# A change to a kernel

A Trainium2 kernel in raw Bass. Each change is traced through the code before it is run; then its result is given, and at the end why.

## The inputs

From the reference program:

~~~python
kernel_name = 'mk_conv_seq_d1_conv_nchw256_r2_31b3e3'
_drawn_inputs = setup_inputs
def setup_inputs(seed: int=0):
    np.random.seed(seed)
    _w = jnp.asarray
    def _rec_inputs():
        import jax
        import jax.numpy as jnp
        _gk = jax.random.key(seed)
        x = 7.22e-05 + 1 * jax.random.normal(jax.random.fold_in(_gk, 1), (8, 128, 32, 32), jnp.float32)
        return x
    x = _rec_inputs()
    def _L0_conv_setup():
        import jax, jax.numpy as jnp
        import numpy as np
        BN_EPS = 1e-05
        key = jax.random.key(seed)
        ks = jax.random.split(key, 8)
        B, C, H, W = (8, 128, 32, 32)
        Ci = 64
        s_in = 1.0 / np.sqrt(C)
        s_int = 1.0 / np.sqrt(Ci)
        return {'x': jax.random.normal(ks[0], (B, C, H, W), jnp.float32), 'w_g': jax.random.normal(ks[1], (Ci, C), jnp.float32) * s_in, 'b_g': jnp.zeros((Ci,), jnp.float32), 'w_theta': jax.random.normal(ks[2], (Ci, C), jnp.float32) * s_in, 'b_theta': jnp.zeros((Ci,), jnp.float32), 'w_phi': jax.random.normal(ks[3], (Ci, C), jnp.float32) * s_in, 'b_phi': jnp.zeros((Ci,), jnp.float32), 'w_out': jax.random.normal(ks[4], (C, Ci), jnp.float32) * s_int, 'b_out': jnp.zeros((C,), jnp.float32), 'bn_gamma': jnp.ones((C,), jnp.float32), 'bn_beta': jnp.zeros((C,), jnp.float32), 'bn_mean': jnp.zeros((C,), jnp.float32), 'bn_var': jnp.ones((C,), jnp.float32)}
    _L0_conv_all = _L0_conv_setup()
    _L0_conv_in = {k: v for k, v in _L0_conv_all.items() if k in ('w_g', 'b_g', 'w_theta', 'b_theta', 'w_phi', 'b_phi', 'w_out', 'b_out', 'bn_gamma', 'bn_beta', 'bn_mean', 'bn_var')}
    del _L0_conv_all
    return {'x': x, 'L0_conv_w_g': _L0_conv_in['w_g'], 'L0_conv_b_g': _L0_conv_in['b_g'], 'L0_conv_w_theta': _L0_conv_in['w_theta'], 'L0_conv_b_theta': _L0_conv_in['b_theta'], 'L0_conv_w_phi': _L0_conv_in['w_phi'], 'L0_conv_b_phi': _L0_conv_in['b_phi'], 'L0_conv_w_out': _L0_conv_in['w_out'], 'L0_conv_b_out': _L0_conv_in['b_out'], 'L0_conv_bn_gamma': _L0_conv_in['bn_gamma'], 'L0_conv_bn_beta': _L0_conv_in['bn_beta'], 'L0_conv_bn_mean': _L0_conv_in['bn_mean'], 'L0_conv_bn_var': _L0_conv_in['bn_var']}
def setup_inputs(seed=0):
    import zlib
    import numpy as np
    out = dict(_drawn_inputs(seed))
    spreads = {'L0_conv_b_g': (0.0, 0.1),
     'L0_conv_b_theta': (0.0, 0.1),
     'L0_conv_b_phi': (0.0, 0.1),
     'L0_conv_b_out': (0.0, 0.1),
     'L0_conv_bn_gamma': (1.0, 0.2),
     'L0_conv_bn_beta': (0.0, 0.1),
     'L0_conv_bn_mean': (0.0, 0.1),
     'L0_conv_bn_var': (1.0, 0.2)}
    factors = {}
    for name, (base, spread) in spreads.items():
        noise = np.random.default_rng([zlib.crc32(name.encode()), seed]).standard_normal(out[name].shape)
        drawn = base * np.exp(spread * noise) if base else spread * noise
        out[name] = jnp.asarray(drawn.astype(out[name].dtype))
    for name, factor in factors.items():
        out[name] = (out[name] * factor).astype(out[name].dtype)
    return out
~~~

## The kernel

This version passes the check below. Parts that the changes do not touch are left out, as marked.

~~~python
def build_nonlocal_attention(nc, x, w_tp_t, w_g_t, w_out_t, channel_vectors, out):
    import math
    from contextlib import ExitStack
    import concourse.bass as bass
    from concourse import mybir
    F32 = mybir.dt.float32
    F32R = mybir.dt.float32r
    F16 = mybir.dt.float16
    ALU = mybir.AluOpType
    ACT = mybir.ActivationFunctionType
    AX = mybir.AxisListType
    B, C, H, W = x.shape
    N = H * W
    CI = w_g_t.shape[1]
    P = 128
    BANK = 512
    EPS = 1e-5
    PROB_SCALE = 2.0 ** 15
    G_TOP = 2.0 ** 14
    G_LEAST = 1e-30
    MT = N // P
    TILES = B * MT
    HALF_TILES = BANK // P
    HALVES = TILES // HALF_TILES
    PER_IMAGE = N // BANK
    STEPS = 2 * MT
    LAG = 4
    STACKS = 6
    PROB_RING = 4
    WARM_UP = 6
    BY_DMA = (1,)
    BY_PE = tuple(slot for slot in range(HALF_TILES) if slot not in BY_DMA)
    MOVED = 16 * len(BY_DMA)
    LOG_SCALE = math.log(PROB_SCALE)
    LAST_HALF = TILES - HALF_TILES
    LAST_PIECES = (slice(0, BANK - P), slice(BANK - P, BANK))
# ... lines 37 to 40 left out
    with ExitStack() as ctx:
        def sbuf(name, shape, dt):
            return ctx.enter_context(nc.sbuf_tensor(name, shape, dt))
        def psum(name, shape, dt=F32):
            return ctx.enter_context(nc.psum_tensor(name, shape, dt))
        def sem(name):
            return ctx.enter_context(nc.semaphore(name))
# ... lines 48 to 57 left out
        BIAS_TP, BIAS_TT, BIAS_PP, B_OUT, GAMMA, BETA, MEAN, VAR = (vec[:, i:i + 1] for i in range(8))
        VAR_EPS, STD, RSTD, INV, MEAN_INV, BETA_SHIFT, BIAS_SUM, SHIFT = (bn[:, i:i + 1] for i in range(8))
# ... lines 60 to 62 left out
        qk = sbuf("qk", [P, N], F32)
        hi = sbuf("hi", [P, N], F32R)
        lo = sbuf("lo", [P, N], F32R)
# ... lines 66 to 73 left out
        g_peak_all = sbuf("g_peak_all", [P, 2], F32)
        g_unit = sbuf("g_unit", [P, 2], F32)
        g_factor = sbuf("g_factor", [P, 2], F32)
        y_unit = sbuf("y_unit", [P, 2], F32)
        resid = [sbuf(f"resid{i}", [P, N], F32) for i in range(2)]
        probs = [sbuf(f"probs{i}", [P, N], F32) for i in range(PROB_RING)]
        neg_max = sbuf("neg_max", [P, STEPS], F32)
        row_sum = sbuf("row_sum", [P, STEPS], F32)
        inv_sum = sbuf("inv_sum", [P, STEPS], F32)
        pt_hi = [sbuf(f"pt_hi{i}", [P, MT, BANK], F16) for i in range(2)]
        pt_lo = [sbuf(f"pt_lo{i}", [P, MT, BANK], F16) for i in range(2)]
        y_norm = sbuf("y_norm", [P, BANK], F32)
        inv_row = [nc.dram_tensor(f"inv_row{i}", (BANK,), F32).ap() for i in range(2)]
        p_hi = [[sbuf(f"p_hi{i}{s}", [P, N], F16) for s in BY_DMA] for i in range(2)]
        p_lo = [[sbuf(f"p_lo{i}{s}", [P, N], F16) for s in BY_DMA] for i in range(2)]
        inv_all = [sbuf(f"inv_all{i}", [P, BANK], F32) for i in range(2)]
        ps_scores = [psum(f"ps_scores{i}", [P, N]) for i in range(2)]
        ps_flip = [psum(f"ps_flip{i}", [P, BANK]) for i in range(2)]
        ps_y = psum("ps_y", [P, BANK])
        ps_misc = psum("ps_misc", [P, BANK])
# ... lines 94 to 102 left out
        stacked = [sem(f"stacked{i}") for i in range(2)]
# ... lines 104 to 118 left out
        proj_ready = sem("proj_ready")
        proj_out = sem("proj_out")
        hi_ready = sem("hi_ready")
        lo_ready = sem("lo_ready")
        g_ready = sem("g_ready")
        g_channels_out = sem("g_channels_out")
        g_flipped = sem("g_flipped")
        g_out = sem("g_out")
        g_peak_ready = sem("g_peak_ready")
        g_peak_spread = sem("g_peak_spread")
        g_peak_read = sem("g_peak_read")
# ... lines 130 to 134 left out
        resid_ready = sem("resid_ready")
# ... lines 136 to 141 left out
        y_ready = sem("y_ready")
# ... lines 143 to 146 left out
        p_hi_ready = sem("p_hi_ready")
        p_lo_ready = sem("p_lo_ready")
        hi_moved = [sem(f"hi_moved{i}") for i in range(2)]
        lo_moved = [sem(f"lo_moved{i}") for i in range(2)]
        inv_spread = [sem(f"inv_spread{i}") for i in range(2)]
        probs_scaled = sem("probs_scaled")
        y_unit_ready = sem("y_unit_ready")
        y_scaled = sem("y_scaled")
        conv_ready = sem("conv_ready")
        result_ready = sem("result_ready")
        block = ctx.enter_context(nc.Block())
        def tile_at(it, k):
            return it * STEPS + k
        def half_at(it, k):
            return it * (STEPS // HALF_TILES) + k // HALF_TILES
        def image_at(it, k):
            return it * (STEPS // MT) + k // MT
        def exists(index, count):
            return not isinstance(index, int) or 0 <= index < count
        def wait(eng, semaphore, value):
            if not isinstance(value, int) or value > 0:
                eng.wait_ge(semaphore, value)
        def tile_is(it, k, t):
            return isinstance(it, int) and tile_at(it, k) == t
        def in_last_half(t):
            return isinstance(t, int) and t >= LAST_HALF
        def by_dma(it, k):
            return k % HALF_TILES in BY_DMA and not in_last_half(tile_at(it, k))
        def flip_at(it, k):
            if in_last_half(tile_at(it, k)):
                return LAST_HALF // HALF_TILES * len(BY_PE) + tile_at(it, k) - LAST_HALF
            before = sum(slot < k % HALF_TILES for slot in BY_PE)
            return it * (STEPS // HALF_TILES * len(BY_PE)) + k // HALF_TILES * len(BY_PE) + before
        def move_at(it, k):
            before = sum(slot < k % HALF_TILES for slot in BY_DMA)
            return it * (STEPS // HALF_TILES * len(BY_DMA)) + k // HALF_TILES * len(BY_DMA) + before
        def moved_by(it, k):
            return it * (STEPS // HALF_TILES // 2 * MOVED) + (k // HALF_TILES // 2 + 1) * MOVED
        def ring_of(k):
            return k // HALF_TILES % 2
        def is_first(image):
            return isinstance(image, int) and image == 0
        def run_steps(eng, step, head=MT):
            turns = (TILES - head - MT) // STEPS
            for k in range(head):
                step(0, k)
            with eng.Fori(0, turns) as it:
                for k in range(head, head + STEPS):
                    step(it, k)
            for k in range(head, TILES - turns * STEPS + LAG):
                step(turns, k)
        @block.sync
        def _(sp):
            def load_x(b, r):
                for c in range(PER_IMAGE):
                    cols = slice(c * BANK, (c + 1) * BANK)
                    src = x_v[:, b, cols] if isinstance(b, int) else x_v[:, bass.ds(b, 1), cols]
                    sp.dma_start(x_in[r][:, cols], src).then_inc(x_arrived[r][c], 16)
# ... lines 205 to 209 left out
            def store(it, k):
                h = half_at(it, k)
                if not exists(h, HALVES):
                    return
                part = (k // HALF_TILES) % PER_IMAGE
                ring = (k // MT) % 2
                sp.wait_ge(result_ready, h + 1)
                cols = slice(part * BANK, (part + 1) * BANK)
                dst = out_v[:, image_at(it, k), cols] if isinstance(h, int) else \
                    out_v[:, bass.ds(image_at(it, k), 1), cols]
                sp.dma_start(dst, resid[ring][:, cols]).then_inc(stored[ring], 16)
            def restack(target, to, source, start, r):
                sp.dma_start(target[to:to + CI, :].bitcast(F32),
                             source[start:start + CI, :].bitcast(F32)).then_inc(stacked[r], 16)
            def turn_hi(t):
                if not by_dma(0, t):
                    return
                ring, slot = ring_of(t), t % HALF_TILES
                wait(sp, y_ready, t // HALF_TILES - 1)
                sp.wait_ge(p_hi_ready, move_at(0, t) + 1)
                sp.dma_start_transpose(pt_hi[ring][:, :, slot * P:(slot + 1) * P],
                                       p_hi[ring][BY_DMA.index(slot)][:, :]).then_inc(hi_moved[ring], 16)
            def turn_lo(t):
                if t < 0 or not by_dma(0, t):
                    return
                ring, slot = ring_of(t), t % HALF_TILES
                sp.wait_ge(p_lo_ready, move_at(0, t) + 1)
                sp.dma_start_transpose(pt_lo[ring][:, :, slot * P:(slot + 1) * P],
                                       p_lo[ring][BY_DMA.index(slot)][:, :]).then_inc(lo_moved[ring], 16)
            def inv_to_row(h):
                if not 0 <= h < HALVES - 1:
                    return
                at = h * HALF_TILES % STEPS
                sp.wait_ge(inv_sum_ready, h + 1)
                wait(sp, inv_spread[h % 2], 16 * (h // 2))
                sp.dma_start(inv_row[h % 2].rearrange("(p t) -> p t", p=P),
                             inv_sum[:, at:at + HALF_TILES]).then_inc(inv_in_row, 16)
            def inv_to_all(h):
                if not 0 <= h < HALVES - 1:
                    return
                sp.wait_ge(inv_in_row, 16 * (h + 1))
                wait(sp, y_scaled, h - 1)
                sp.dma_start(inv_all[h % 2][:, :],
                             inv_row[h % 2].unsqueeze(0).to_broadcast([P, BANK])).then_inc(inv_spread[h % 2], 16)
            def image(it, k):
                b, r = image_at(it, k), (k // MT) % 2
                inv_to_row(2 * b - 1)
                store(it, k - 2 * MT + HALF_TILES)
                if exists(b + 2, B):
                    sp.wait_ge(g_ready, b + 1)
                    sp.wait_ge(resid_ready, b + 1)
                    load_x(b + 2, r)
                turn_hi(MT * b + BY_DMA[0])
                inv_to_all(2 * b - 1)
                turn_lo(MT * b + BY_DMA[0])
                if exists(b + 1, B):
                    sp.wait_ge(hi_ready, b + 1)
                    restack(theta_hl[1 - r], 0, hi, 0, 1 - r)
                    restack(phi_hh[1 - r], 0, hi, CI, 1 - r)
                    restack(phi_hh[1 - r], CI, hi, CI, 1 - r)
                store(it, k - MT)
                inv_to_row(2 * b)
                if exists(b + 1, B):
                    sp.wait_ge(lo_ready, 2 * b + 2)
                    restack(theta_hl[1 - r], CI, lo, 0, 1 - r)
                    restack(phi_ll[1 - r], 0, lo, CI, 1 - r)
                    restack(phi_ll[1 - r], CI, lo, CI, 1 - r)
                inv_to_all(2 * b)
                turn_hi(MT * b + HALF_TILES + BY_DMA[0])
                turn_lo(MT * b + HALF_TILES + BY_DMA[0])
            for it in range(B // 2):
                image(it, 0)
                image(it, MT)
# ... lines 283 to 291 left out
        def _(pool):
# ... lines 293 to 297 left out
            def hold(semaphore, value):
                if not isinstance(value, int):
                    pool.reg_mov(level, value)
                    pool.wait_ge(ident_ready, 1)
                    pool.wait_ge(semaphore, level)
                elif value > 0:
                    pool.wait_ge(semaphore, value)
            def step(it, k):
                b, j, r = image_at(it, k), k % MT, k // MT % 2
                t = tile_at(it, k - 1)
                if in_last_half(t) and t < TILES:
                    p = probs[(k - 1) % PROB_RING]
                    at = (k - 1) % STEPS
                    hold(inv_sum_ready, HALVES - 1 + t - LAST_HALF + 1)
                    nc.gpsimd.tensor_scalar(out=p[:, :], in0=p[:, :], scalar1=inv_sum[:, at:at + 1],
                                            scalar2=1.0, op0=ALU.mult, op1=ALU.mult).then_inc(probs_scaled, 1)
                if exists(t, TILES) and by_dma(it, k - 1):
                    ring, n = ring_of(k - 1), BY_DMA.index((k - 1) % HALF_TILES)
                    p, high, low = probs[(k - 1) % PROB_RING], p_hi[ring][n], p_lo[ring][n]
                    hold(probs_ready, t + 1)
                    hold(hi_moved[ring], moved_by(it, k - 1) - MOVED)
                    nc.gpsimd.tensor_scalar(out=high[:, :], in0=p[:, :], scalar1=1.0, scalar2=0.0,
                                            op0=ALU.mult, op1=ALU.add).then_inc(p_hi_ready, 1)
                    hold(p_hi_ready, move_at(it, k - 1) + 1)
                    hold(lo_moved[ring], moved_by(it, k - 1) - MOVED)
                    nc.gpsimd.tensor_tensor(low[:, :], p[:, :], high[:, :],
                                            ALU.subtract).then_inc(p_lo_ready, 1)
                if j == 0 and exists(b, B) and not is_first(b):
                    hold(g_factor_ready, b + 1)
                    nc.gpsimd.tensor_scalar(out=g_parts[r][:, :, 0:CI], in0=g_raw[:, :, :],
                                            scalar1=g_factor[:, r:r + 1], scalar2=1.0,
                                            op0=ALU.mult, op1=ALU.mult).then_inc(g_hi_ready, 1)
                    nc.gpsimd.tensor_scalar(out=g_scaled[:, :, :], in0=g_raw[:, :, :],
                                            scalar1=g_factor[:, r:r + 1], scalar2=1.0,
                                            op0=ALU.mult, op1=ALU.mult).then_inc(g_scaled_ready, 1)
                if j == 1 and exists(b, B) and not is_first(b):
                    hold(g_hi_ready, b + 1)
                    hold(g_scaled_ready, b)
                    nc.gpsimd.tensor_tensor(g_parts[r][:, :, CI:2 * CI], g_scaled[:, :, :],
                                            g_parts[r][:, :, 0:CI], ALU.subtract).then_inc(g_split, 1)
                if j == 2 and exists(b + 1, B):
                    hold(proj_out, 2 * b + 2)
                    if not is_first(b):
                        hold(stacked[r], it * 16 * STACKS + 16 * STACKS * ((k // MT + 1) // 2))
                    nc.gpsimd.tensor_scalar(out=hi[:, :], in0=qk[:, :], scalar1=1.0, scalar2=0.0,
                                            op0=ALU.mult, op1=ALU.add).then_inc(hi_ready, 1)
                if j in (3, 4) and exists(b + 1, B):
                    cols = slice((j - 3) * BANK, (j - 2) * BANK)
                    hold(hi_ready, b + 1)
                    nc.gpsimd.tensor_tensor(lo[:, cols], qk[:, cols], hi[:, cols].bitcast(F32),
                                            ALU.subtract).then_inc(lo_ready, 1)
                if j == 5 and exists(b + 2, B):
                    hold(g_ready, b + 2)
                    split_x(it * 16 + 16 * (k // STEPS + 2), r, 0)
                    split_x(b + 2, r, 1)
                if j == 7 and exists(b + 2, B):
                    split_x(b + 2, r, 2)
                if j == 1 and exists(b, B):
                    hold(shift_ready, 1)
                    for c in range(PER_IMAGE):
                        hold(x_arrived[r][c], it * 16 + 16 * (k // STEPS + 1))
                    hold(stored[r], it * 16 * PER_IMAGE + 16 * PER_IMAGE * (k // STEPS))
                    nc.gpsimd.tensor_scalar(out=resid[r][:, :], in0=x_in[r][:, :], scalar1=SHIFT, scalar2=1.0,
                                            op0=ALU.add, op1=ALU.mult).then_inc(resid_ready, 1)
            def split_x(count, r, part):
                if part == 0:
                    for c in range(PER_IMAGE):
                        hold(x_arrived[r][c], count)
                    nc.gpsimd.tensor_scalar(out=x_hi[:, :], in0=x_in[r][:, :], scalar1=1.0, scalar2=0.0,
                                            op0=ALU.mult, op1=ALU.add).then_inc(x_hi_ready, 1)
                else:
                    cols = slice((part - 1) * BANK, part * BANK)
                    hold(x_hi_ready, count)
                    nc.gpsimd.tensor_tensor(x_lo[:, cols], x_in[r][:, cols], x_hi[:, cols].bitcast(F32),
                                            ALU.subtract).then_inc(x_lo_ready, 1)
# ... lines 373 to 384 left out
        def _(act):
            def evacuate_g(b, source, target):
                wait(act, g_split, b)
                nc.scalar.activation(target, source, ACT.Copy).then_inc(g_out, 1)
            def scale_y(h, r, source, cols):
                act.wait_ge(y_ready, h + 1)
                nc.scalar.activation(y_norm[:, cols], source, ACT.Copy,
                                     scale=y_unit[:, r:r + 1]).then_inc(y_scaled, 1)
# ... lines 393 to 405 left out
            def step(it, k):
                image, j = image_at(it, k), k % MT
                if j in (1, 2) and exists(image + 1, B):
                    c = j - 1
                    act.wait_ge(proj_ready, 2 * image + c + 1)
                    wait(act, lo_ready, 2 * image)
                    nc.scalar.activation(qk[:, c * BANK:(c + 1) * BANK], ps_misc[:, :], ACT.Identity,
                                         bias=BIAS_TP).then_inc(proj_out, 1)
                if j == 4 and exists(image + 1, B):
                    act.wait_ge(g_ready, image + 2)
                    nc.scalar.activation(g_channels[:, :], ps_misc[:, :], ACT.Copy).then_inc(g_channels_out, 1)
                if j == 5 and exists(image + 1, B):
                    act.wait_ge(g_flipped, image + 1)
                    evacuate_g(image + 1, ps_misc[:, :].rearrange("p (a c i) -> p a c i", c=PER_IMAGE, i=CI),
                               g_raw[:, :, :].rearrange("p (c a) i -> p a c i", c=PER_IMAGE))
# ... lines 421 to 446 left out
        def _(dve):
# ... lines 448 to 466 left out
            def peak_of_g(b, r):
                dve.wait_ge(g_out, b + 1)
                wait(dve, g_peak_spread, b - 1)
                nc.vector.tensor_reduce(out=g_peak[:, r:r + 1], in_=g_raw[:, :, :], op=ALU.max, axis=AX.XY,
                                        apply_absolute_value=True).then_inc(g_peak_ready, 1)
            def row_maximum(it, k):
                top = neg_max[:, k % STEPS:k % STEPS + 1]
                dve.wait_ge(scores_ready, tile_at(it, k) + 1)
                nc.vector.tensor_reduce(
                    out=top, in_=ps_scores[k % 2][:, :], op=ALU.max, axis=AX.X,
                    negate=True).then_inc(row_max_ready if by_dma(it, k) else max_ready, 1)
                if by_dma(it, k):
                    dve.wait_ge(row_max_ready, move_at(it, k) + 1)
                    nc.vector.tensor_scalar(out=top, in0=top, scalar1=LOG_SCALE, scalar2=None,
                                            op0=ALU.add).then_inc(max_ready, 1)
            def add_residual(h, target, source):
                dve.wait_ge(conv_ready, h + 1)
                nc.vector.scalar_tensor_tensor(out=target, in0=source, scalar=INV, in1=target,
                                               op0=ALU.mult, op1=ALU.add).then_inc(result_ready, 1)
            def scale_y(h, half, r, image, spread):
                dve.wait_ge(y_unit_ready, image + 1)
                dve.wait_ge(inv_spread[half], spread)
                dve.wait_ge(y_ready, h + 1)
                nc.vector.scalar_tensor_tensor(
                    out=y_norm[:, :].rearrange("c (t p) -> c t p", p=P),
                    in0=ps_y[:, :].rearrange("c (t p) -> c t p", p=P), scalar=y_unit[:, r:r + 1],
                    in1=inv_all[half][:, :].rearrange("c (p t) -> c t p", t=HALF_TILES),
                    op0=ALU.mult, op1=ALU.mult).then_inc(y_scaled, 1)
            row_maximum(0, 0)
            dve.wait_ge(g_bias_ready, 1)
            nc.vector.tensor_tensor(BIAS_SUM, ps_flip[1][:, 0:1], B_OUT, ALU.add).then_inc(bn_step, 1)
# ... lines 498 to 500 left out
            def step(it, k):
                image, j = image_at(it, k), k % MT
                t = tile_at(it, k - 1)
                if exists(t, TILES) and ((k - 1) % HALF_TILES == HALF_TILES - 1 or in_last_half(t)):
# ... lines 505 to 509 left out
                    else:
                        nc.vector.reciprocal(inv_sum[:, cols], row_sum[:, cols]).then_inc(inv_raw_ready, 1)
                        dve.wait_ge(inv_raw_ready, half_at(it, k - 1) + 1)
                        moved = inv_sum[:, cols.start + BY_DMA[0]:cols.start + BY_DMA[-1] + 1:2]
                        nc.vector.tensor_scalar(out=moved, in0=moved, scalar1=PROB_SCALE, scalar2=None,
                                                op0=ALU.mult).then_inc(inv_sum_ready, 1)
                h = half_at(it, k - 10)
                if j % HALF_TILES == 2 and exists(h, HALVES - 2):
                    scale_y(h, (k - 10) // HALF_TILES % 2, (k - 10) // MT % 2, image_at(it, k - 10),
                            it * (8 * STEPS // HALF_TILES) + 16 * ((k - 10) // MT + 1))
                if tile_is(it, k, TILES + 1):
                    scale_y(HALVES - 2, 0, 1, B - 1, 8 * HALVES)
                h = half_at(it, k - 11)
                if j % HALF_TILES == 3 and exists(h, HALVES - 2):
                    ring, part = (k - 11) // MT % 2, (k - 11) // HALF_TILES % PER_IMAGE
                    dve.wait_ge(resid_ready, image_at(it, k - 11) + 1)
                    add_residual(h, resid[ring][:, part * BANK:(part + 1) * BANK], ps_misc[:, :])
                if tile_is(it, k, 1):
                    peak_of_g(0, 0)
                if j == 6 and exists(image + 1, B):
                    peak_of_g(image + 1, (k // MT + 1) % 2)
                if j == (2 if is_first(image) else 0) and exists(image, B):
                    r = k // MT % 2
                    dve.wait_ge(g_peak_spread, image + 1)
                    spread = ps_y if is_first(image) else ps_misc
                    nc.vector.tensor_reduce(out=g_peak_all[:, r:r + 1], in_=spread[:, 0:P], op=ALU.max,
                                            axis=AX.X).then_inc(g_peak_read, 1)
                    dve.wait_ge(g_peak_read, image + 1)
                    nc.vector.tensor_scalar(out=g_unit[:, r:r + 1], in0=g_peak_all[:, r:r + 1],
# ... lines 539 to 566 left out
                t = tile_at(it, k + 1)
                if exists(t, TILES):
                    row_maximum(it, k + 1)
            run_steps(dve, step)
            dve.wait_ge(resid_ready, B)
            add_residual(HALVES - 2, resid[1][:, 0:BANK], ps_misc[:, :])
            add_residual(HALVES - 1, resid[1][:, BANK:N - P], ps_scores[1][:, 0:BANK - P])
            add_residual(HALVES, resid[1][:, N - P:N], ps_scores[0][:, BANK:BANK + P])
        @block.tensor
        def _(pe):
            def first_g(tiles):
                for m in tiles:
                    last = nc.tensor.matmul(ps_flip[0][:, m * CI:(m + 1) * CI], x_in[0][:, m * P:(m + 1) * P],
                                            wg[:, :], start=True, stop=True)
                return last
# ... lines 582 to 594 left out
            def spread_peak(b, r, target):
                pe.wait_ge(g_peak_ready, b + 1)
                nc.tensor.transpose(target, g_peak[:, r:r + 1].to_broadcast([P, P]),
                                    ident[:, :]).then_inc(g_peak_spread, 1)
            def sum_high(ring, r, target, to, cols):
                for m in range(MT):
                    nc.tensor.matmul(target[:, to], g_parts[r][:, m, :], pt_hi[ring][:, m, cols],
                                     start=(m == 0), stop=False, skip_group_check=True)
            def sum_low(ring, r, target, to, cols):
                for m in range(MT):
                    side = m % 2
                    last = nc.tensor.matmul(target[side * CI:(side + 1) * CI, to], g_parts[r][:, m, 0:CI],
                                            pt_lo[ring][:, m, cols], start=False, stop=(m >= MT - 2),
                                            skip_group_check=True)
                last.then_inc(y_ready, 1)
            def convolve(h, target, cols):
                pe.wait_ge(y_scaled, h + 1)
                nc.tensor.matmul(target, wout[:, 0:C], y_norm[:, cols],
                                 start=True, stop=True).then_inc(conv_ready, 1)
# ... lines 614 to 629 left out
            def step(it, k):
# ... lines 631 to 653 left out
                if j in (0, 1) and more:
                    if j == 0:
                        if isinstance(image, int) and image == 0:
                            pe.wait_ge(w_lo_ready, 1)
                        pe.wait_ge(x_lo_ready, 2 * image + 1)
                        if not is_first(image):
                            pe.wait_ge(g_peak_read, image + 1)
                    else:
                        pe.wait_ge(x_lo_ready, 2 * image + 2)
                        pe.wait_ge(proj_out, 2 * image + 1)
                    cols = slice(j * BANK, (j + 1) * BANK)
                    for n, (w, xs) in enumerate(((w_tp_hi, x_hi), (w_tp_lo, x_hi), (w_tp_hi, x_lo))):
                        last = nc.tensor.matmul(ps_misc[:, :], w[:, :], xs[:, cols],
                                                start=(n == 0), stop=(n == 2))
                    last.then_inc(proj_ready, 1)
                h = half_at(it, k - 10)
                if j % HALF_TILES == 2 and exists(h, HALVES - 2):
                    if more:
                        pe.wait_ge(*((proj_out, 2 * image + 2) if j == 2 else (g_out, image + 2)))
                    else:
                        wait(pe, result_ready, h)
                    convolve(h, ps_misc[:, :], slice(0, BANK))
                if j == 3 and more:
                    wait(pe, proj_out, 2 * image + 2)
                    wait(pe, result_ready, 2 * image - 1)
                    for c in range(PER_IMAGE):
                        last = nc.tensor.matmul(ps_misc[c * CI:(c + 1) * CI, :], wg[:, :],
                                                x_in[(k // MT + 1) % 2][:, c * BANK:(c + 1) * BANK],
                                                start=True, stop=True, skip_group_check=True)
                    last.then_inc(g_ready, 1)
                if j == 4 and more:
                    pe.wait_ge(g_channels_out, image + 1)
                    for a in range(HALF_TILES):
                        last = nc.tensor.transpose(ps_misc[:, a * P:(a + 1) * P],
# ... lines 688 to 690 left out
                if exists(h, HALVES - 2):
                    ring, r = ring_of(k - 6), (k - 6) // MT % 2
                    if quarter == 1:
                        pe.wait_ge(pt_lo_ready, 2 * flip_at(it, k - 7 + HALF_TILES))
                        pe.wait_ge(hi_moved[ring], moved_by(it, k - 6))
                        pe.wait_ge(g_split, image_at(it, k - 6) + 1)
                        wait(pe, y_scaled, h)
                        sum_high(ring, r, ps_y, slice(0, BANK), slice(0, BANK))
                    if quarter == 3:
                        pe.wait_ge(lo_moved[ring], moved_by(it, k - 6))
                        sum_low(ring, r, ps_y, slice(0, BANK), slice(0, BANK))
                if tile_is(it, k, 1):
                    spread_peak(0, 0, ps_y[:, 0:P])
                if j == 7 and more:
                    wait(pe, result_ready, 2 * image)
                    spread_peak(image + 1, (k // MT + 1) % 2, ps_misc[:, 0:P])
                if tile_is(it, k, TILES - 1):
                    pe.wait_ge(pt_lo_ready, 2 * flip_at(0, LAST_HALF))
                    pe.wait_ge(hi_moved[0], moved_by(0, LAST_HALF - HALF_TILES))
                    pe.wait_ge(g_split, B)
                    pe.wait_ge(y_scaled, HALVES - 2)
                    sum_high(0, 1, ps_y, slice(0, BANK), slice(0, BANK))
                if tile_is(it, k, TILES):
                    pe.wait_ge(lo_moved[0], moved_by(0, LAST_HALF - HALF_TILES))
# ... lines 715 to 727 left out
def kernel(x, L0_conv_w_g, L0_conv_b_g, L0_conv_w_theta, L0_conv_b_theta, L0_conv_w_phi, L0_conv_b_phi,
# ... lines 729 to 733 left out
    def rows(*parts):
        return np.ascontiguousarray(np.stack([np.asarray(p) for p in parts], axis=1))
# ... lines 736 to 747 left out
    args = [nc.dram_tensor(name, a.shape, mybir.dt.from_np(a.dtype), kind="ExternalInput").ap()
            for name, a in arrays.items()]
    shape = arrays["x_in_dram"].shape
    out = nc.dram_tensor("out_dram", shape, mybir.dt.float32, kind="ExternalOutput").ap()
# ... lines 752 to 754 left out
~~~

## The check

Each version is built for the chip and then run in the instruction-level simulator with its race detector on. The run must end, and the outputs must be finite and agree with the reference within bounds. A version can fail by a data race, a semaphore race, a deadlock, NaN or inf, wrong values, a read of memory that it has not written, or a refusal by the build. The simulator fills memory that was never written with NaN and refuses most reads of bytes that still belong to an earlier tile.

## Change 1, to the kernel above

~~~diff
--- before.py
+++ after.py
@@ -82,6 +82,7 @@
         inv_sum = sbuf("inv_sum", [P, STEPS], F32)
         pt_hi = [sbuf(f"pt_hi{i}", [P, MT, BANK], F16) for i in range(2)]
         pt_lo = [sbuf(f"pt_lo{i}", [P, MT, BANK], F16) for i in range(2)]
+        y_raw = sbuf("y_raw", [P, BANK], F32)
         y_norm = sbuf("y_norm", [P, BANK], F32)
         inv_row = [nc.dram_tensor(f"inv_row{i}", (BANK,), F32).ap() for i in range(2)]
         p_hi = [[sbuf(f"p_hi{i}{s}", [P, N], F16) for s in BY_DMA] for i in range(2)]
@@ -151,6 +152,7 @@
         inv_spread = [sem(f"inv_spread{i}") for i in range(2)]
         probs_scaled = sem("probs_scaled")
         y_unit_ready = sem("y_unit_ready")
+        y_raw_ready = sem("y_raw_ready")
         y_scaled = sem("y_scaled")
         conv_ready = sem("conv_ready")
         result_ready = sem("result_ready")
@@ -222,7 +224,7 @@
                 sp.dma_start(target[to:to + CI, :].bitcast(F32),
                              source[start:start + CI, :].bitcast(F32)).then_inc(stacked[r], 16)
             def turn_hi(t):
-                if not by_dma(0, t):
+                if t < 0 or not by_dma(0, t):
                     return
                 ring, slot = ring_of(t), t % HALF_TILES
                 wait(sp, y_ready, t // HALF_TILES - 1)
@@ -254,29 +256,28 @@
             def image(it, k):
                 b, r = image_at(it, k), (k // MT) % 2
                 inv_to_row(2 * b - 1)
+                turn_hi(MT * b - HALF_TILES + BY_DMA[0])
                 store(it, k - 2 * MT + HALF_TILES)
+                turn_lo(MT * b - HALF_TILES + BY_DMA[0])
                 if exists(b + 2, B):
                     sp.wait_ge(g_ready, b + 1)
                     sp.wait_ge(resid_ready, b + 1)
                     load_x(b + 2, r)
-                turn_hi(MT * b + BY_DMA[0])
                 inv_to_all(2 * b - 1)
-                turn_lo(MT * b + BY_DMA[0])
                 if exists(b + 1, B):
                     sp.wait_ge(hi_ready, b + 1)
                     restack(theta_hl[1 - r], 0, hi, 0, 1 - r)
                     restack(phi_hh[1 - r], 0, hi, CI, 1 - r)
                     restack(phi_hh[1 - r], CI, hi, CI, 1 - r)
-                store(it, k - MT)
-                inv_to_row(2 * b)
-                if exists(b + 1, B):
                     sp.wait_ge(lo_ready, 2 * b + 2)
                     restack(theta_hl[1 - r], CI, lo, 0, 1 - r)
                     restack(phi_ll[1 - r], 0, lo, CI, 1 - r)
                     restack(phi_ll[1 - r], CI, lo, CI, 1 - r)
+                inv_to_row(2 * b)
+                turn_hi(MT * b + BY_DMA[0])
+                store(it, k - MT)
+                turn_lo(MT * b + BY_DMA[0])
                 inv_to_all(2 * b)
-                turn_hi(MT * b + HALF_TILES + BY_DMA[0])
-                turn_lo(MT * b + HALF_TILES + BY_DMA[0])
             for it in range(B // 2):
                 image(it, 0)
                 image(it, MT)
@@ -311,18 +312,37 @@
                     hold(inv_sum_ready, HALVES - 1 + t - LAST_HALF + 1)
                     nc.gpsimd.tensor_scalar(out=p[:, :], in0=p[:, :], scalar1=inv_sum[:, at:at + 1],
                                             scalar2=1.0, op0=ALU.mult, op1=ALU.mult).then_inc(probs_scaled, 1)
-                if exists(t, TILES) and by_dma(it, k - 1):
-                    ring, n = ring_of(k - 1), BY_DMA.index((k - 1) % HALF_TILES)
-                    p, high, low = probs[(k - 1) % PROB_RING], p_hi[ring][n], p_lo[ring][n]
+                h = half_at(it, k - 10)
+                if k % HALF_TILES == 2 and exists(h, HALVES - 2):
+                    normalise_y(h, (k - 10) // HALF_TILES % 2,
+                                it * (8 * STEPS // HALF_TILES) + 16 * ((k - 10) // MT + 1))
+                if tile_is(it, k, TILES + 1):
+                    normalise_y(HALVES - 2, 0, 8 * HALVES)
+                if j == 2 and exists(b + 1, B):
+                    hold(proj_out, 2 * b + 2)
+                    if not is_first(b):
+                        hold(stacked[r], it * 16 * STACKS + 16 * STACKS * ((k // MT + 1) // 2))
+                    nc.gpsimd.tensor_scalar(out=hi[:, :], in0=qk[:, :], scalar1=1.0, scalar2=0.0,
+                                            op0=ALU.mult, op1=ALU.add).then_inc(hi_ready, 1)
+                if j == 3 and exists(b + 1, B):
+                    hold(hi_ready, b + 1)
+                    for c in range(PER_IMAGE):
+                        cols = slice(c * BANK, (c + 1) * BANK)
+                        nc.gpsimd.tensor_tensor(lo[:, cols], qk[:, cols], hi[:, cols].bitcast(F32),
+                                                ALU.subtract).then_inc(lo_ready, 1)
+                t = tile_at(it, k - 2)
+                if exists(t, TILES) and by_dma(it, k - 2):
+                    ring, n = ring_of(k - 2), BY_DMA.index((k - 2) % HALF_TILES)
+                    p, high, low = probs[(k - 2) % PROB_RING], p_hi[ring][n], p_lo[ring][n]
                     hold(probs_ready, t + 1)
-                    hold(hi_moved[ring], moved_by(it, k - 1) - MOVED)
+                    hold(hi_moved[ring], moved_by(it, k - 2) - MOVED)
                     nc.gpsimd.tensor_scalar(out=high[:, :], in0=p[:, :], scalar1=1.0, scalar2=0.0,
                                             op0=ALU.mult, op1=ALU.add).then_inc(p_hi_ready, 1)
-                    hold(p_hi_ready, move_at(it, k - 1) + 1)
-                    hold(lo_moved[ring], moved_by(it, k - 1) - MOVED)
+                    hold(p_hi_ready, move_at(it, k - 2) + 1)
+                    hold(lo_moved[ring], moved_by(it, k - 2) - MOVED)
                     nc.gpsimd.tensor_tensor(low[:, :], p[:, :], high[:, :],
                                             ALU.subtract).then_inc(p_lo_ready, 1)
-                if j == 0 and exists(b, B) and not is_first(b):
+                if j == 5 and exists(b, B) and not is_first(b):
                     hold(g_factor_ready, b + 1)
                     nc.gpsimd.tensor_scalar(out=g_parts[r][:, :, 0:CI], in0=g_raw[:, :, :],
                                             scalar1=g_factor[:, r:r + 1], scalar2=1.0,
@@ -330,35 +350,31 @@
                     nc.gpsimd.tensor_scalar(out=g_scaled[:, :, :], in0=g_raw[:, :, :],
                                             scalar1=g_factor[:, r:r + 1], scalar2=1.0,
                                             op0=ALU.mult, op1=ALU.mult).then_inc(g_scaled_ready, 1)
-                if j == 1 and exists(b, B) and not is_first(b):
                     hold(g_hi_ready, b + 1)
                     hold(g_scaled_ready, b)
                     nc.gpsimd.tensor_tensor(g_parts[r][:, :, CI:2 * CI], g_scaled[:, :, :],
                                             g_parts[r][:, :, 0:CI], ALU.subtract).then_inc(g_split, 1)
-                if j == 2 and exists(b + 1, B):
-                    hold(proj_out, 2 * b + 2)
-                    if not is_first(b):
-                        hold(stacked[r], it * 16 * STACKS + 16 * STACKS * ((k // MT + 1) // 2))
-                    nc.gpsimd.tensor_scalar(out=hi[:, :], in0=qk[:, :], scalar1=1.0, scalar2=0.0,
-                                            op0=ALU.mult, op1=ALU.add).then_inc(hi_ready, 1)
-                if j in (3, 4) and exists(b + 1, B):
-                    cols = slice((j - 3) * BANK, (j - 2) * BANK)
-                    hold(hi_ready, b + 1)
-                    nc.gpsimd.tensor_tensor(lo[:, cols], qk[:, cols], hi[:, cols].bitcast(F32),
-                                            ALU.subtract).then_inc(lo_ready, 1)
-                if j == 5 and exists(b + 2, B):
-                    hold(g_ready, b + 2)
+                if j == 6 and exists(b + 2, B):
+                    hold(proj_ready, 2 * b + 2)
                     split_x(it * 16 + 16 * (k // STEPS + 2), r, 0)
                     split_x(b + 2, r, 1)
-                if j == 7 and exists(b + 2, B):
-                    split_x(b + 2, r, 2)
-                if j == 1 and exists(b, B):
+                if j == 0 and exists(b + 1, B) and not is_first(b):
+                    split_x(b + 1, 1 - r, 2)
+                if j == 0 and exists(b, B):
                     hold(shift_ready, 1)
                     for c in range(PER_IMAGE):
                         hold(x_arrived[r][c], it * 16 + 16 * (k // STEPS + 1))
                     hold(stored[r], it * 16 * PER_IMAGE + 16 * PER_IMAGE * (k // STEPS))
                     nc.gpsimd.tensor_scalar(out=resid[r][:, :], in0=x_in[r][:, :], scalar1=SHIFT, scalar2=1.0,
                                             op0=ALU.add, op1=ALU.mult).then_inc(resid_ready, 1)
+            def normalise_y(h, half, spread):
+                hold(inv_spread[half], spread)
+                hold(y_raw_ready, h + 1)
+                hold(conv_ready, h)
+                nc.gpsimd.tensor_tensor(y_norm[:, :].rearrange("c (t p) -> c t p", p=P),
+                                        y_raw[:, :].rearrange("c (t p) -> c t p", p=P),
+                                        inv_all[half][:, :].rearrange("c (p t) -> c t p", t=HALF_TILES),
+                                        ALU.mult).then_inc(y_scaled, 1)
             def split_x(count, r, part):
                 if part == 0:
                     for c in range(PER_IMAGE):
@@ -386,6 +402,11 @@
             def evacuate_g(b, source, target):
                 wait(act, g_split, b)
                 nc.scalar.activation(target, source, ACT.Copy).then_inc(g_out, 1)
+            def evacuate_y(h, r):
+                act.wait_ge(y_ready, h + 1)
+                wait(act, y_scaled, h)
+                nc.scalar.activation(y_raw[:, :], ps_y[:, :], ACT.Copy,
+                                     scale=y_unit[:, r:r + 1]).then_inc(y_raw_ready, 1)
             def scale_y(h, r, source, cols):
                 act.wait_ge(y_ready, h + 1)
                 nc.scalar.activation(y_norm[:, cols], source, ACT.Copy,
@@ -411,10 +432,16 @@
                     wait(act, lo_ready, 2 * image)
                     nc.scalar.activation(qk[:, c * BANK:(c + 1) * BANK], ps_misc[:, :], ACT.Identity,
                                          bias=BIAS_TP).then_inc(proj_out, 1)
-                if j == 4 and exists(image + 1, B):
+                h = half_at(it, k - 10)
+                if j % HALF_TILES == 2 and exists(h, HALVES - 2):
+                    act.wait_ge(y_unit_ready, image_at(it, k - 10) + 1)
+                    evacuate_y(h, (k - 10) // MT % 2)
+                if tile_is(it, k, TILES + 1):
+                    evacuate_y(HALVES - 2, 1)
+                if j == 6 and exists(image + 1, B):
                     act.wait_ge(g_ready, image + 2)
                     nc.scalar.activation(g_channels[:, :], ps_misc[:, :], ACT.Copy).then_inc(g_channels_out, 1)
-                if j == 5 and exists(image + 1, B):
+                if j == 7 and exists(image + 1, B):
                     act.wait_ge(g_flipped, image + 1)
                     evacuate_g(image + 1, ps_misc[:, :].rearrange("p (a c i) -> p a c i", c=PER_IMAGE, i=CI),
                                g_raw[:, :, :].rearrange("p (c a) i -> p a c i", c=PER_IMAGE))
@@ -483,15 +510,6 @@
                 dve.wait_ge(conv_ready, h + 1)
                 nc.vector.scalar_tensor_tensor(out=target, in0=source, scalar=INV, in1=target,
                                                op0=ALU.mult, op1=ALU.add).then_inc(result_ready, 1)
-            def scale_y(h, half, r, image, spread):
-                dve.wait_ge(y_unit_ready, image + 1)
-                dve.wait_ge(inv_spread[half], spread)
-                dve.wait_ge(y_ready, h + 1)
-                nc.vector.scalar_tensor_tensor(
-                    out=y_norm[:, :].rearrange("c (t p) -> c t p", p=P),
-                    in0=ps_y[:, :].rearrange("c (t p) -> c t p", p=P), scalar=y_unit[:, r:r + 1],
-                    in1=inv_all[half][:, :].rearrange("c (p t) -> c t p", t=HALF_TILES),
-                    op0=ALU.mult, op1=ALU.mult).then_inc(y_scaled, 1)
             row_maximum(0, 0)
             dve.wait_ge(g_bias_ready, 1)
             nc.vector.tensor_tensor(BIAS_SUM, ps_flip[1][:, 0:1], B_OUT, ALU.add).then_inc(bn_step, 1)
@@ -513,26 +531,19 @@
                         moved = inv_sum[:, cols.start + BY_DMA[0]:cols.start + BY_DMA[-1] + 1:2]
                         nc.vector.tensor_scalar(out=moved, in0=moved, scalar1=PROB_SCALE, scalar2=None,
                                                 op0=ALU.mult).then_inc(inv_sum_ready, 1)
-                h = half_at(it, k - 10)
-                if j % HALF_TILES == 2 and exists(h, HALVES - 2):
-                    scale_y(h, (k - 10) // HALF_TILES % 2, (k - 10) // MT % 2, image_at(it, k - 10),
-                            it * (8 * STEPS // HALF_TILES) + 16 * ((k - 10) // MT + 1))
-                if tile_is(it, k, TILES + 1):
-                    scale_y(HALVES - 2, 0, 1, B - 1, 8 * HALVES)
-                h = half_at(it, k - 11)
-                if j % HALF_TILES == 3 and exists(h, HALVES - 2):
-                    ring, part = (k - 11) // MT % 2, (k - 11) // HALF_TILES % PER_IMAGE
-                    dve.wait_ge(resid_ready, image_at(it, k - 11) + 1)
+                h = half_at(it, k - 12)
+                if j % HALF_TILES == 0 and exists(h, HALVES - 2):
+                    ring, part = (k - 12) // MT % 2, (k - 12) // HALF_TILES % PER_IMAGE
+                    dve.wait_ge(resid_ready, image_at(it, k - 12) + 1)
                     add_residual(h, resid[ring][:, part * BANK:(part + 1) * BANK], ps_misc[:, :])
                 if tile_is(it, k, 1):
                     peak_of_g(0, 0)
-                if j == 6 and exists(image + 1, B):
-                    peak_of_g(image + 1, (k // MT + 1) % 2)
-                if j == (2 if is_first(image) else 0) and exists(image, B):
+                if j == 0 and exists(image, B) and not is_first(image):
+                    peak_of_g(image, k // MT % 2)
+                if j == (2 if is_first(image) else 3) and exists(image, B):
                     r = k // MT % 2
                     dve.wait_ge(g_peak_spread, image + 1)
-                    spread = ps_y if is_first(image) else ps_misc
-                    nc.vector.tensor_reduce(out=g_peak_all[:, r:r + 1], in_=spread[:, 0:P], op=ALU.max,
+                    nc.vector.tensor_reduce(out=g_peak_all[:, r:r + 1], in_=ps_y[:, 0:P], op=ALU.max,
                                             axis=AX.X).then_inc(g_peak_read, 1)
                     dve.wait_ge(g_peak_read, image + 1)
                     nc.vector.tensor_scalar(out=g_unit[:, r:r + 1], in0=g_peak_all[:, r:r + 1],
@@ -656,8 +667,7 @@
                         if isinstance(image, int) and image == 0:
                             pe.wait_ge(w_lo_ready, 1)
                         pe.wait_ge(x_lo_ready, 2 * image + 1)
-                        if not is_first(image):
-                            pe.wait_ge(g_peak_read, image + 1)
+                        wait(pe, result_ready, 2 * image - 2)
                     else:
                         pe.wait_ge(x_lo_ready, 2 * image + 2)
                         pe.wait_ge(proj_out, 2 * image + 1)
@@ -666,22 +676,18 @@
                         last = nc.tensor.matmul(ps_misc[:, :], w[:, :], xs[:, cols],
                                                 start=(n == 0), stop=(n == 2))
                     last.then_inc(proj_ready, 1)
-                h = half_at(it, k - 10)
-                if j % HALF_TILES == 2 and exists(h, HALVES - 2):
-                    if more:
-                        pe.wait_ge(*((proj_out, 2 * image + 2) if j == 2 else (g_out, image + 2)))
-                    else:
-                        wait(pe, result_ready, h)
-                    convolve(h, ps_misc[:, :], slice(0, BANK))
-                if j == 3 and more:
-                    wait(pe, proj_out, 2 * image + 2)
+                if j == 2 and exists(image, B) and not is_first(image):
+                    pe.wait_ge(y_raw_ready, 2 * image - 1)
+                    spread_peak(image, k // MT % 2, ps_y[:, 0:P])
+                if j == 5 and more:
                     wait(pe, result_ready, 2 * image - 1)
+                    pe.wait_ge(proj_out, 2 * image + 2)
                     for c in range(PER_IMAGE):
                         last = nc.tensor.matmul(ps_misc[c * CI:(c + 1) * CI, :], wg[:, :],
                                                 x_in[(k // MT + 1) % 2][:, c * BANK:(c + 1) * BANK],
                                                 start=True, stop=True, skip_group_check=True)
                     last.then_inc(g_ready, 1)
-                if j == 4 and more:
+                if j == 6 and more:
                     pe.wait_ge(g_channels_out, image + 1)
                     for a in range(HALF_TILES):
                         last = nc.tensor.transpose(ps_misc[:, a * P:(a + 1) * P],
@@ -694,21 +700,27 @@
                         pe.wait_ge(pt_lo_ready, 2 * flip_at(it, k - 7 + HALF_TILES))
                         pe.wait_ge(hi_moved[ring], moved_by(it, k - 6))
                         pe.wait_ge(g_split, image_at(it, k - 6) + 1)
-                        wait(pe, y_scaled, h)
+                        wait(pe, y_raw_ready, h)
+                        if j == 3 and not is_first(image):
+                            pe.wait_ge(g_peak_read, image + 1)
                         sum_high(ring, r, ps_y, slice(0, BANK), slice(0, BANK))
                     if quarter == 3:
                         pe.wait_ge(lo_moved[ring], moved_by(it, k - 6))
                         sum_low(ring, r, ps_y, slice(0, BANK), slice(0, BANK))
+                h = half_at(it, k - 11)
+                if j % HALF_TILES == 3 and exists(h, HALVES - 2):
+                    if more:
+                        pe.wait_ge(*((proj_out, 2 * image + 2) if j == 3 else (g_out, image + 2)))
+                    else:
+                        wait(pe, result_ready, h)
+                    convolve(h, ps_misc[:, :], slice(0, BANK))
                 if tile_is(it, k, 1):
                     spread_peak(0, 0, ps_y[:, 0:P])
-                if j == 7 and more:
-                    wait(pe, result_ready, 2 * image)
-                    spread_peak(image + 1, (k // MT + 1) % 2, ps_misc[:, 0:P])
                 if tile_is(it, k, TILES - 1):
                     pe.wait_ge(pt_lo_ready, 2 * flip_at(0, LAST_HALF))
                     pe.wait_ge(hi_moved[0], moved_by(0, LAST_HALF - HALF_TILES))
                     pe.wait_ge(g_split, B)
-                    pe.wait_ge(y_scaled, HALVES - 2)
+                    pe.wait_ge(y_raw_ready, HALVES - 2)
                     sum_high(0, 1, ps_y, slice(0, BANK), slice(0, BANK))
                 if tile_is(it, k, TILES):
                     pe.wait_ge(lo_moved[0], moved_by(0, LAST_HALF - HALF_TILES))
~~~

### Trace

1. The diff, in order.
   - New SBUF `y_raw` [128, 512] F32 and semaphore `y_raw_ready`.
   - SP: `turn_hi` gains `t < 0`. `image` moves the transposes one half later and groups the restacks.
   - Pool: new `normalise_y` (`y_raw`, `inv_all`, `y_norm`, `y_scaled`). The probability split moves from k-1 to k-2, the g split to j=5, and `split_x` to j=6 and the next j=0. `resid` moves to j=0, and `lo` is all at j=3.
   - Act: new `evacuate_y` (`ps_y` to `y_raw`). The g evacuations move to j=6 and j=7.
   - DVE: `scale_y` is removed, `add_residual` goes from k-11 to k-12, `peak_of_g` to j=0, and the peak read to j=3 from `ps_y`.
   - PE: the j=0 wait becomes `result_ready`. The peak spread goes to j=2 in `ps_y`, g to j=5 and j=6, and the convolution from k-10 to k-11.

2. Constants: N=1024, MT=8, TILES=64, HALVES=16, STEPS=16. With the default `head=MT`, `run_steps` issues k=0..7 with `it` the integer 0, then `eng.Fori(0, 3)` with k=8..23 and a symbolic `it`, then k=8..19 with `it`=3 (tiles 56 to 67). `exists` returns True for any non-integer index, so a bound is enforced only in the head and the tail.

3. SP transposes. Image b turns tiles 8b-3 and 8b+1. For b=0 the first is -3, returned by the new `t < 0`. For b=7 they are 53 and 57; tile 61 lies in the last half and is not `by_dma`. Every moved tile 1, 5, ..., 57 appears once, so `hi_moved` and `lo_moved` keep their totals.

4. New y path, sizes and operands. `y_raw` adds 2 KiB per partition. Act reads PSUM and writes SBUF. Pool's `tensor_tensor` takes `y_raw` and `inv_all`, both SBUF, which respects the rule of the Trainium skill's page "PSUM — Partial Sum Buffer" that GpSimd cannot touch PSUM. `y_raw` is written before its read: `hold(y_raw_ready, h + 1)`. It is not overwritten early: `wait(act, y_scaled, h)`.

5. Indices of `normalise_y`. The steps k=10, 14, 18, 22 give h = 4it+0..3, and the head's k=2 and k=6 give -2 and -1, rejected as integers. The spread value for h=3 is 16*((22-10)//8+1)=32, equal to 16*(3//2+1). Tile 65 passes 8*16=128 for h=14, which equals 16*8. `y_norm` is protected by `hold(conv_ready, h)`. These counts agree.

6. `ps_y` sharing. With `sum_high` at k=4h+7 and `sum_low` at 4h+9 (taken from the `flip_at` and j==3 arguments, since the line defining `quarter` is left out), the spread at j=2 waits `y_raw_ready` 2i-1, so half 2i-2 is already out. The next `sum_high`, at j=3, waits `g_peak_read` image+1. The spread therefore sits between two guarded uses. Is `y_unit` rewritten while Act still reads it? DVE's rewrite follows `g_peak_spread`, which follows that same `y_raw_ready` wait, so older evacuations are complete.

7. g path. Pool's j=5 split waits `g_factor_ready`, which follows PE's spread; PE issues it after the older sums over that `g_parts[r]`. The skill's TensorE page states that matmuls complete in program order. `evacuate_g` at j=7 waits `g_split` b, so `g_raw` is not overwritten before the split has read it.

8. Convolution at k-11: j%4==3, so the first loop step is k=11 with h=4it. The head's k=3 and k=7 give -2 and -1, rejected. The tail's k=15 (tile 63) gives h=13. No extra trip appears here.

9. Residual: `h = half_at(it, k - 12)` under `if j % HALF_TILES == 0 and exists(h, HALVES - 2)`. Head k=0 and k=4 give -3 and -2, rejected as integers. The loop begins at k=8: j=0, and (8-12)//4 = -1, so h = 4it-1. Is it rejected when it=0? The index is symbolic, so `exists` is True and the instructions are emitted for every trip. On later trips h=3 and h=7 are real halves; on trip 0, h is -1, which does not exist. The old offset, k-11 with j%4==3, first fired in the loop at k=11 with h=0, so it never had this case.

10. What runs on trip 0 at k=8: ring = (-4)//8 % 2 = 1, part = (-4)//4 % 2 = 1. The waits are `resid_ready` at image_at(it, -4)+1 = 2it-1+1 = 0 and `conv_ready` at h+1 = 0; both pass at once. DVE then reads `ps_misc`, reads and writes `resid[1][:, 512:1024]`, and increments `result_ready`.

11. Does another line order that access against Pool? Pool's first write to `resid[1]` is at its step k=8 (j=0, b=1), after `shift_ready` and `x_arrived`. The spurious DVE operation waits on nothing that follows this write, and Pool waits there on nothing DVE emits after that operation. `resid_ready`, the intended guard, is asked for 0. The read-modify-write and the Pool write of the same columns are unordered. If DVE goes first, it also reads SBUF that was never written.

12. `ps_misc` on the same trip: PE's j=0 projection waits `result_ready` at 2*image-2 with image=1, that is 0. Its matmuls into `ps_misc` are unordered with the DVE read of the same bank, which the skill's PSUM page treats as a collision case.

13. The extra increment leaves `result_ready` one too high. SP's `store` of half 0 asks for 1, which the spurious operation already supplies, so the DMA can read `resid[0]` before its residual add. PE's later `result_ready` wait at j=0 likewise passes one residual early, allowing `ps_misc` to be overwritten during DVE's read. Nothing here withholds an increment, so a hang is not indicated.

14. Forecast: the k-12 shift makes the loop's first trip run a residual add for half -1, whose waits are all zero. Its conflicts with Pool on `resid[1]` and with PE on `ps_misc` are unordered on every schedule, so a data race should be reported first. Reading unwritten bytes or wrong values rank below it, since they depend on timing. The moved y, g and transpose paths close on the printed lines.

Verdict before the run: it fails with a data race (chance of passing: 4 in 100).

### Result

The version failed with a data race.

~~~text
PsumBankConflict: PSUM bank conflict (core 0): DVE READ(ps_misc) and the earlier PE WRITE(ps_misc) both use PSUM bank 7, partitions 0-31, and nothing orders them: the earlier instruction is PE instruction #124 and engine DVE is only synchronized with PE instructions through #101.
Prior Instruction I-1904 :  PE Matmult out=[dt.float32@ps_misc_set:[[512, 128], [1, 512]]] in=[dt.float32r@x_lo_set:[[1024, 128], [1, 512]], dt.float32r@w_tp_hi_set:[[128, 128], [1, 128]]] start_tensor_calc=False stop_tensor_calc=True tile_size=(128, 128) tile_position=(0, 0)  update:S[proj_ready]++1
Current Instruction I-1330 : DVE TensorScalarPtr wait:S[conv_ready]>=R[DVE_tmp_1320] out=[dt.float32@resid1_set+512:[[1024, 128], [1, 512]]] in=[dt.float32@ps_misc_set:[[512, 128], [1, 512]], dt.float32@bn_set+3:[[8, 128], [1, 1]], dt.float32@resid1_set+512:[[1024, 128], [1, 512]]] op0=AluOpType.mult reverse0=False op1=AluOpType.add reverse1=False apply_transpose=False is_tensor_scalar_addr=False is_scalar_tensor_tensor=True is_tensor_tensor_scan=False negate_second_output=False  update:S[result_ready]++1
~~~

## Trying a fix

Steps 9, 10 and 12 found this fault: the DVE read of `ps_misc` in bank 7, writing `resid1` from column 512, against PE #124 with DVE synchronized only through #101. A repair must keep loop trip 0 from emitting half -1. The dropped `g_peak_read` wait also ordered image 1's projection after `g_out`; that wait needs replacing.

~~~diff
--- before.py
+++ after.py
@@ -579,5 +579,5 @@
                 if exists(t, TILES):
                     row_maximum(it, k + 1)
-            run_steps(dve, step)
+            run_steps(dve, step, MT + 1)
             dve.wait_ge(resid_ready, B)
             add_residual(HALVES - 2, resid[1][:, 0:BANK], ps_misc[:, :])
@@ -669,4 +669,6 @@
                         pe.wait_ge(x_lo_ready, 2 * image + 1)
                         wait(pe, result_ready, 2 * image - 2)
+                        if not is_first(image):
+                            pe.wait_ge(g_out, image + 1)
                     else:
                         pe.wait_ge(x_lo_ready, 2 * image + 2)
~~~

DVE now issues k=8 with `it` the integer 0, so `exists` rejects half -1. The loop makes two trips over k=9 to 24, and the tail runs k=9 to 35, still ending at tile 67. The `g_out` wait asks for an evacuation that Act issues one step earlier. The risk lies in left-out DVE lines that may not accept the larger k, and in a second fault hidden by the first; the printed counts all balance. Chance of passing: 77 in 100.

The patched version passed the check.

The pass confirms that `MT + 1` cures the fault, and that the left-out DVE lines accept k up to 35; the patched version was not run on a chip. The `g_out` wait was not tested alone. "That wait needs replacing" is a guess, since left-out PE lines may order that pair; from image 2 on, the j=7 `convolve` already waits for the same count. If those lines do order it, the wait only repeats an order that is already there.

## Why change 1 failed

`exists` checks a bound only for an integer index, so the first k that a stage meets inside `Fori` must already give a real half on trip 0. Before the change, `k - 11` with `j % HALF_TILES == 3` first fired in the loop at k=11 with h=0, and its `h + 1` waits asked for real counts.

By the code and the skill's PSUM page a chip is harmed (not run): a simultaneous TensorE write and VectorE read of one bank and quadrant raises an error and mostly returns wrong data, and the extra `result_ready` releases stores early.

The trace in hindsight. The forecast was right, with the right cause. Steps 9, 10 and 12 decided it and hold. The result confirms the `ps_misc` pair; the `resid[1]` overlap of step 11 and the early `store` of step 13 were not reported, but both come from the same false add and are absent from the patched version. Step 6 took the k of `sum_high` and `sum_low` from arguments, since the line defining `quarter` is left out; the passing run raised no objection there. The last sentence of step 14 says too much: no printed line orders PE's projection into `ps_misc` at k=8 after Act's `evacuate_g` at k=7, so the g path closes there only if left-out lines order that pair.

To carry over. When a pipeline stage's lag grows inside a loop with a symbolic index, recompute its index at the loop's first trip: a bound helper that accepts every non-integer lets -1 through, and waits of `h + 1` then ask for 0.
